# A change to a kernel

A Trainium2 kernel in raw Bass. Each change is traced through the code before it is run; then its result is given, and at the end why.

## The kernel

This version passes the check below. Parts that the changes do not touch are left out, as marked.

~~~python
from contextlib import ExitStack
import numpy as np
import concourse.bass as bass
from concourse import mybir
F32 = mybir.dt.float32
F32R = mybir.dt.float32r
BF16 = mybir.dt.bfloat16
U32 = mybir.dt.uint32
I32 = mybir.dt.int32
ALU = mybir.AluOpType
ACT = mybir.ActivationFunctionType
AX_X = mybir.AxisListType.X
P = 128
# ... lines 14 to 37 left out
AHD = 16
# ... lines 39 to 67 left out
    def sb(self, name, shape, dt=F32):
        return self.ctx.enter_context(self.nc.sbuf_tensor(f"sb_{self.name}_{name}", shape, dt))
    def ps(self, name, shape, dt=F32):
# ... lines 71 to 80 left out
class BlockNorm:
# ... lines 82 to 138 left out
    def turn(self, pe, it, b, k, bank, first=False):
        pe.wait_ge(self.s_xn, it * NB + b + 1)
        if not first:
# ... lines 142 to 152 left out
    def transpose(self, pe, it, psum):
        for b in range(NB):
            for k in range(KD):
                self.turn(pe, it, b, k, psum(b, k), first=True)
# ... lines 157 to 176 left out
        s_c, s_w, s_x, s_k, s_bm = (m.sem(n) for n in ("c_in", "wmod_in", "x_in", "const_in", "bmix_in"))
# ... lines 178 to 264 left out
def gated_recurrence(nc, a, keep):
    x, modf, ident = keep["x"], keep["modf"], keep["ident"]
    with ExitStack() as ctx:
# ... lines 268 to 304 left out
        s_w, s_wm, s_bm = m.sem("w_in"), m.sem("wmix_in"), m.sem("bmix_in")
# ... lines 306 to 320 left out
        with nc.Block() as block:
# ... lines 322 to 333 left out
            def _(act):
# ... lines 335 to 347 left out
                def first(s):
# ... lines 349 to 390 left out
                first(0)
                for s in range(US):
# ... lines 393 to 397 left out
                    if s + 1 < US:
                        first(s + 1)
# ... lines 400 to 599 left out
            def _(pe):
# ... lines 601 to 625 left out
                def mix(n, gs):
# ... lines 627 to 631 left out
                    for g in gs:
                        for k in range(KD):
                            i = nc.tensor.matmul(pso[:, k].rearrange("p (c t) -> p c t", t=CHUNK),
# ... lines 635 to 637 left out
                                                 skip_group_check=True)
# ... lines 639 to 691 left out
def route_tokens(nc, a, keep, t):
    x, modf, ident = keep["x"], keep["modf"], keep["ident"]
    w_in, w_sw = t["w_in"], t["w_sw"]
    TI = NB * TB
    UF = NB * KF
    with ExitStack() as ctx:
# ... lines 698 to 709 left out
        before = m.sb("before", [P, P], BF16)
        ones = m.sb("ones", [P, P], BF16)
        zeros = m.sb("zeros", [P, D])
        score = m.sb("score", [P, TI, EXP])
        top = m.sb("top", [P, TI, 8])
# ... lines 715 to 747 left out
        names = ("w_load ones score scorecp top topi topf pick chosen es es1 gate rank run place placed rowf rowu row "
                 "hmul h gated pair silu hid out og xadd pad padzero table settle")
        (s_w, s_ones, s_score, s_scorecp, s_top, s_topi, s_topf, s_pick, s_chosen, s_es, s_es1, s_gate, s_rank, s_run,
# ... lines 751 to 753 left out
        with nc.Block() as block:
            @block.sync
            def _(sp):
# ... lines 757 to 770 left out
                sp.dma_start(spare.rearrange("(n p) d -> p n d", p=P), zeros[:].unsqueeze(1).broadcast_to([P, SPARE, D])
                             ).then_inc(s_padzero, 16)
            @block.gpsimd
            def _(pool):
                pool.dma_start(before[:], a["before"]).then_inc(s_b, 16)
                pool.wait_ge(s_w, 16 * 9)
                with pool.Fori(0, NBLK) as it:
# ... lines 778 to 789 left out
                    for n in range(TI):
                        for c in range(2):
                            pool.indirect_dma_start(t["sorted"], bass.IndirectOffsetOnAxis(ap=rowu[:, n, c:c + 1], axis=0),
# ... lines 793 to 800 left out
                for e in range(EXP):
                    pool.indirect_dma_start(t["sorted"], bass.IndirectOffsetOnAxis(ap=padu[:, e:e + 1], axis=0),
                                            zeros[:], None).then_inc(s_padded, 16)
# ... lines 804 to 806 left out
            def _(act):
# ... lines 808 to 810 left out
                def step(it, ahead):
                    nc.scalar.preload_act_table_set(LN_SET)
                    act.wait_ge(s_top, it + 1)
                    nc.scalar.activation(gate[:], top[:, :, 0:2], ACT.Exp, scale=-1.0).then_inc(s_es, 1)
# ... lines 815 to 829 left out
            def _(dve):
                nc.vector.memset(ones[:], 1.0).then_inc(s_ones, 1)
                nc.vector.memset(zeros[:], 0.0).then_inc(s_ones, 2)
# ... lines 833 to 835 left out
                def step(it, ahead):
# ... lines 837 to 842 left out
                    for n in range(TI):
                        i = nc.vector.max(top[:, n], score[:, n])
                    i.then_inc(s_top, 1)
                    dve.wait_ge(s_top, u)
                    nc.vector.memset(norm.settle[:], 0.0)
                    for n in range(TI):
                        i = nc.vector.max_index(topi[:, n], top[:, n], score[:, n])
# ... lines 850 to 887 left out
                    for c in range(2):
                        i = nc.vector.tensor_reduce(rowf[:, :, c:c + 1], place[:, c], AX_X, ALU.add)
# ... lines 890 to 930 left out
                one(nc.vector.tensor_reduce(blocks[:], over[:], AX_X, ALU.add))
# ... lines 932 to 937 left out
                one(nc.vector.tensor_reduce(bexp[:], past[:, 0], AX_X, ALU.add))
                one(nc.vector.tensor_reduce(brow[:, 0], past[:, 1], AX_X, ALU.add))
# ... lines 940 to 956 left out
                one(nc.vector.tensor_reduce(moved[:], above[:, 1], AX_X, ALU.add))
                one(nc.vector.tensor_tensor(moved[:], flat, moved[:], ALU.subtract))
                one(nc.vector.tensor_copy(t["row"][:].rearrange("p i n c -> p (i n c)"), moved[:]))
            @block.tensor
            def _(pe):
# ... lines 962 to 965 left out
                def step(it, ahead):
# ... lines 967 to 983 left out
                    def ranks():
                        pe.wait_ge(s_chosen, it + 1)
                        nc.tensor.matmul(psr[:, 0:TI * EXP], before[:], chosen[:].rearrange("p t e -> p (t e)"),
                                         start=True, stop=False, skip_group_check=True)
                        for n in range(TI - 1):
                            nc.tensor.matmul(psr[:, (n + 1) * EXP:TI * EXP].rearrange("p (t e) -> p t e", e=EXP), ones[:],
                                             chosen[:, n:n + 1].broadcast_to([P, TI - 1 - n, EXP]), start=False,
                                             stop=False, skip_group_check=True)
                        for n in range(TI):
                            i = nc.tensor.matmul(psr[:, TI * EXP:(TI + 1) * EXP], ones[:], chosen[:, n], start=False,
                                                 stop=(n == TI - 1), skip_group_check=True)
                        i.then_inc(s_rank, 1)
                    def down(b):
# ... lines 997 to 999 left out
                        for f in range(KF):
                            if ahead and b:
                                norm.turn(pe, it + 1, f // KD, f % KD, pst[:])
                            for n in range(TB):
                                i = nc.tensor.matmul(pso[:, n], hid[:, b, f, n * P:(n + 1) * P], w_out[:, f],
                                                     start=(f == 0 and n % 2 == 0), stop=(f == KF - 1 and n % 2 == 1),
                                                     skip_group_check=True)
# ... lines 1007 to 1131 left out
                    for f in range(KF):
                        i = nc.tensor.transpose(psh[:, f * P:(f + 1) * P], hid[:, k % 2, f * P:(f + 1) * P], ident[:])
                    i.then_inc(s_hturned, 1)
                def down(base, k):
                    e = pe.value_load(t["block_expert"][0:1, bass.ds(base + k, 1)], min_val=0, max_val=EXP)
                    pe.wait_ge(s_hidT, base + k + 1)
                    if k:
                        pe.wait_ge(s_res, base + k)
                    else:
                        pe.wait_ge(s_wo, 16 * (EXP + 1))
                    for f in range(KF):
                        i = nc.tensor.matmul(pso[:, 0:D], hidT[:, k % 2, f * P:(f + 1) * P],
                                             w_out[:, bass.ds(e, 1), f].rearrange("p a f -> p (a f)"),
                                             start=(f == 0), stop=(f == KF - 1))
                    i.then_inc(s_out, 1)
                pe.wait_ge(t["w_here"], 16 * 2 * EXP)
                turn(0, 0)
                turn(0, 1)
                up(0, 0)
                def step(base, k):
                    turn_hidden(base, k - 1)
                    if not (isinstance(base, int) and k + 1 >= XBLOCKS):
                        turn(base, k + 1)
                    up(base, k)
                    down(base, k - 1)
                pipeline(pe, step)
                turn_hidden(0, XBLOCKS - 1)
                down(0, XBLOCKS - 1)
        m.clear()
def windowed_attention(nc, a, keep):
    x, modf, ident, row, results = keep["x"], keep["modf"], keep["ident"], keep["row"], keep["results"]
    SC = float(AHD) ** -0.5
    RINGS = 3
    PLAIN, TURNED = 4, 2
    PARTS = 12
    GOT = 4
    with ExitStack() as ctx:
        m = Pool(nc, ctx, "win")
        got = m.sb("got", [P, GOT, 2, D])
        total = m.sb("total", [P, 2, D])
        stats = m.sb("stats", [P, 2, 6])
        mv = m.sb("mv", [P, 2, 2])
        lnv = m.sb("lnv", [P, 2])
        rstd = m.sb("rstd", [P, 2])
        nmr = m.sb("nmr", [P, 2])
        xn = m.sb("xn", [P, 2, D])
        hT = m.sb("hT", [P, 2, KD, P])
        wq = m.sb("wq", [P, KD, AG * P])
        wk = m.sb("wk", [P, KD, P])
        wv = m.sb("wv", [P, KD, AKV * AHD])
        wo = m.sb("wo", [P, AG, D])
        wog = m.sb("wog", [P, NB, AG, D])
        kbias = m.sb("kbias", [P, 1])
        share = m.sb("share", [P, P])
        mask = m.sb("mask", [P, 4, P], BF16)
        identb = m.sb("identb", [P, P], BF16)
        kT = m.sb("kT", [P, NT, P])
        v = m.sb("v", [P, NT, AKV, 2, AHD])
        q = m.sb("q", [P, RINGS, AG, P])
        qm = m.sb("qm", [P, 2, AG, P])
# ... lines 1192 to 1197 stand in the diff
        pst = m.ps("pst", [P, TURNED, 512])
        pso = m.ps("pso", [P, 512])
        psm = m.ps("psm", [P, 512])
        (s_w, s_pad, s_wog, s_sum, s_gated, s_in, s_st, s_mv, s_ln, s_rstd, s_nmr, s_xn, s_tr, s_hT, s_qp, s_q, s_kvp,
         s_k, s_v, s_s, s_top, s_tt, s_qm, s_sT, s_e, s_pv, s_raw, s_share, s_logs, s_inv, s_oT, s_out, s_x) = (
            m.sem(n) for n in ("w_in pad gated_wo sum gated in stats mv lnv rstd nmr xn tr hT qp q kvp k v scores top topT "
                               "qm scoresT exp pv raw share logs inv oT out xadd").split())
        s_got = [keep["soft"].sem(f"win_got{n}") for n in range(GOT)]
        s_masks = keep["soft"].sem("win_masks_in")
        SLOTS_PER_UNIT = AH // 2
        def where(u):
            return u // TPB, u % TPB
        def key_tiles(u):
            b, t = where(u)
            return [n for n in (u - 1, u, u + 1) if 0 <= n - b * TPB < TPB]
        def groups_before(u):
            return sum(len(key_tiles(n)) for n in range(u))
        def in_order(n):
            k, j = n // 2, n % 2
            return k // 2, k % 2 * 2 + j
        def steps(step):
            for s in range(-2, NT + 2):
                step(s)
        with nc.Block() as block:
            @block.sync
            def _(sp):
                sp.dma_start(wq[:], a["att_wq"].rearrange("(k p) n -> p k n", p=P)).then_inc(s_w, 16)
                sp.dma_start(wk[:], a["att_wk"].rearrange("(k p) n -> p k n", p=P)).then_inc(s_w, 16)
                sp.dma_start(wv[:], a["att_wv"].rearrange("(k p) n -> p k n", p=P)).then_inc(s_w, 16)
# ... lines 1227 to 1232 stand in the diff
                    b, t = where(u)
                    if u >= GOT:
                        pool.wait_ge(s_sum, u - GOT + 1)
                    for c in range(2):
                        pool.indirect_dma_start(got[:, u % GOT, c], None, results, bass.IndirectOffsetOnAxis(
                            ap=row[:, t // TB, b * TB + t % TB, c:c + 1], axis=0)).then_inc(s_got[u % GOT], 16)
                def combine(u):
                    b, t = where(u)
                    pool.wait_ge(s_got[u % GOT], (u // GOT + 1) * 32)
                    if u >= 2:
                        pool.wait_ge(s_in, u - 1)
                    nc.gpsimd.tensor_tensor(total[:, u % 2], got[:, u % GOT, 0], got[:, u % GOT, 1], ALU.add).then_inc(s_sum, 1)
                    pool.wait_ge(s_sum, u + 1)
                    nc.gpsimd.tensor_tensor(total[:, u % 2], total[:, u % 2], keep["gates"][:, 0, 1, b], ALU.mult
                                            ).then_inc(s_gated, 1)
                    pool.wait_ge(s_gated, u + 1)
                    nc.gpsimd.tensor_tensor(x[:, u], x[:, u], total[:, u % 2], ALU.add).then_inc(s_in, 1)
                gather(0)
                gather(1)
                nc.gpsimd.memset(top[:], 0.0).then_inc(s_pad, 1)
                combine(0)
                gather(2)
                combine(1)
                for dst, name in ((mask, "win_mask"), (identb, "ident")):
                    pool.dma_start(dst[:], a[name]).then_inc(s_masks, 16)
                nc.gpsimd.memset(v[:, :, :, 1], 1.0).then_inc(s_pad, 1)
                gather(3)
                for u in range(2, NT):
                    combine(u)
                    if u + 2 < NT:
                        gather(u + 2)
            @block.scalar
            def _(act):
                def deviation(u):
                    act.wait_ge(s_mv, u + 1)
                    nc.scalar.activation(lnv[:, u % 2:u % 2 + 1], mv[:, u % 2, 1:2], ACT.Ln,
                                         bias=keep["eps"][:, 0:1]).then_inc(s_ln, 1)
                    act.wait_ge(s_ln, u + 1)
                    nc.scalar.activation(rstd[:, u % 2:u % 2 + 1], lnv[:, u % 2:u % 2 + 1], ACT.Exp, scale=-0.5
                                         ).then_inc(s_rstd, 1)
                def normalise(u):
                    act.wait_ge(s_nmr, u + 1)
                    if u >= 2:
                        act.wait_ge(s_tr, u - 1)
                    nc.scalar.activation(xn[:, u % 2], x[:, u], ACT.Identity, scale=rstd[:, u % 2:u % 2 + 1],
                                         bias=nmr[:, u % 2:u % 2 + 1]).then_inc(s_xn, 1)
                def modulate(u):
                    b, _ = where(u)
                    act.wait_ge(s_tr, u + 1)
                    if u >= 2:
                        act.wait_ge(s_kvp, u - 1)
                    for k in range(KD):
                        n = NB * k + b
                        i = nc.scalar.activation(hT[:, u % 2, k], psm[:, k * P:(k + 1) * P], ACT.Identity,
                                                 scale=modf[:, 1, SCALE_A, n:n + 1], bias=modf[:, 1, SHIFT_A, n:n + 1])
                    i.then_inc(s_hT, 1)
                def copy_queries(u):
                    act.wait_ge(s_qp, u + 1)
                    if u >= RINGS:
                        act.wait_ge(s_s, (u - RINGS + 1) * AH)
# ... lines 1293 to 1298 left out
                        if n >= PARTS:
                            act.wait_ge(s_pv, (n - PARTS) // 4 + 1)
                        nc.scalar.activation(pT[:, n % PARTS], pst[:, n % TURNED], ACT.Exp, scale=SC).then_inc(s_e, 1)
                def copy_output(u):
                    act.wait_ge(s_pv, groups_before(u + 1))
                    if u:
                        act.wait_ge(s_share, u)
                        act.wait_ge(s_oT, u)
                    nc.scalar.copy(raw[:], pso[:]).then_inc(s_raw, 1)
                def invert_sums(u):
                    act.wait_ge(s_share, u + 1)
                    if u:
                        act.wait_ge(s_oT, u)
                    nc.scalar.activation(inverse[:], psm[:], ACT.Ln).then_inc(s_logs, 1)
                    act.wait_ge(s_logs, u + 1)
                    nc.scalar.activation(inverse[:], inverse[:], ACT.Exp, scale=-1.0).then_inc(s_inv, 1)
                def step(s):
                    for k in range(SLOTS_PER_UNIT):
                        if 0 <= s - 1 < NT and 0 <= k - 2 < 2 * len(key_tiles(s - 1)):
                            exps(s - 1, k - 2)
                        if k == 2 and 0 <= s - 2 < NT:
                            invert_sums(s - 2)
                        if k == 0 and s + 2 < NT:
                            normalise(s + 2)
                        if k == 1 and 0 <= s - 2 < NT:
                            copy_output(s - 2)
                        if k == 1 and s + 2 < NT:
                            modulate(s + 2)
                        if k == 3 and s + 2 < NT:
                            copy_queries(s + 2)
                        if k == 6 and s + 3 < NT:
                            deviation(s + 3)
                nc.scalar.preload_act_table_set(LN_SET)
                deviation(0)
                steps(step)
            @block.vector
            def _(dve):
                def statistics(u):
                    dve.wait_ge(s_in, u + 1)
                    nc.vector.bn_stats(stats[:, u % 2], x[:, u]).then_inc(s_st, 1)
                    dve.wait_ge(s_st, u + 1)
                    if u >= 2:
                        dve.wait_ge(s_ln, u - 1)
                    nc.vector.bn_aggr(mv[:, u % 2], stats[:, u % 2]).then_inc(s_mv, 1)
                def offsets(u):
                    dve.wait_ge(s_rstd, u + 1)
                    dve.wait_ge(s_mv, u + 1)
                    if u >= 2:
                        dve.wait_ge(s_xn, u - 1)
                    nc.vector.scalar_tensor_tensor(out=nmr[:, u % 2:u % 2 + 1], in0=mv[:, u % 2, 0:1], scalar=-1.0,
                                                   in1=rstd[:, u % 2:u % 2 + 1], op0=ALU.mult, op1=ALU.mult).then_inc(s_nmr, 1)
                def copy_keys(u):
                    dve.wait_ge(s_kvp, u + 1)
                    nc.vector.tensor_scalar(kT[:, u], psm[:, 0:P], kbias[:, 0:1], None, ALU.add).then_inc(s_k, 1)
                    nc.vector.tensor_copy(v[:, u, :, 0], psm[:, P:P + AKV * AHD].rearrange("p (c d) -> p c d", c=AKV)
                                          ).then_inc(s_v, 1)
                def maxima(u, k):
                    keys = len(key_tiles(u)) * P
                    n = u * AH + 2 * k
                    g, c = in_order(2 * k)
# ... lines 1359 to 1366 stand in the diff
                        dve.wait_ge(s_sT, groups_before(u - 1) * 4)
                    nc.vector.tensor_tensor(qm[:, u % 2].rearrange("p g n -> p (g n)"), psm[:],
                                            q[:, u % RINGS].rearrange("p g n -> p (g n)"), ALU.add).then_inc(s_qm, 1)
                def divide(u):
                    dve.wait_ge(s_inv, u + 1)
                    if u:
                        dve.wait_ge(s_out, u)
                    nc.vector.tensor_tensor(oT[:].rearrange("p g n -> p (g n)"), raw[:], inverse[:], ALU.mult).then_inc(s_oT, 1)
                def add_output(u):
                    dve.wait_ge(s_out, u + 1)
                    nc.vector.tensor_tensor(x[:, u], psm[:, 0:D], x[:, u], ALU.add).then_inc(s_x, 1)
                def step(s):
                    for k in range(SLOTS_PER_UNIT):
                        if 0 <= s < NT:
                            maxima(s, k)
                        if k == 0 and 0 <= s - 1 < NT:
                            place_maxima(s - 1)
                        if k == 2 and 0 <= s - 2 < NT:
                            divide(s - 2)
                        if k == 4 and 0 <= s - 2 < NT:
                            add_output(s - 2)
                        if k == 5 and s + 2 < NT:
                            copy_keys(s + 2)
                        if k == 6 and s + 3 < NT:
                            statistics(s + 3)
                        if k == 7 and s + 3 < NT:
# ... lines 1393 to 1399 stand in the diff
                dve.wait_ge(s_pad, 2)
                steps(step)
            @block.tensor
            def _(pe):
                def turn_input(u):
                    pe.wait_ge(s_xn, u + 1)
                    if u:
                        pe.wait_ge(s_v, u)
                    if u >= 3:
                        pe.wait_ge(s_qm, u - 2)
                    for k in range(KD):
                        i = nc.tensor.transpose(psm[:, k * P:(k + 1) * P], xn[:, u % 2, k * P:(k + 1) * P], ident[:])
                    i.then_inc(s_tr, 1)
                def project_queries(u):
                    pe.wait_ge(s_hT, u + 1)
                    if u >= 4:
                        pe.wait_ge(s_logs, u - 3)
                    for g in range(AG):
                        for k in range(KD):
                            i = nc.tensor.matmul(psm[:, g * P:(g + 1) * P], wq[:, k, g * P:(g + 1) * P], hT[:, u % 2, k],
                                                 start=(k == 0), stop=(k == KD - 1))
                    i.then_inc(s_qp, 1)
                def project_keys(u):
                    pe.wait_ge(s_q, u + 1)
                    if u >= 4:
                        pe.wait_ge(s_x, u - 3)
                    for k in range(KD):
                        nc.tensor.matmul(psm[:, 0:P], wk[:, k], hT[:, u % 2, k], start=(k == 0), stop=(k == KD - 1))
                    for k in range(KD):
# ... lines 1429 to 1449 stand in the diff
                        n = groups_before(u) * 4 + 2 * k + j
                        if n >= TURNED:
                            pe.wait_ge(s_e, n - TURNED + 1)
                        if key != u:
                            kind = 2 if key < u else 3
                            nc.tensor.matmul(pst[:, n % TURNED].rearrange("p (g n) -> p g n", g=AG), identb[:],
                                             mask[:, kind:kind + 1].broadcast_to([P, AG, P]), start=True, stop=False,
                                             skip_group_check=True)
                def scores(u, k, j):
                    keys = key_tiles(u)
                    if k == 0 and j == 0:
                        pe.wait_ge(s_k, keys[-1] + 1)
                        pe.wait_ge(s_q, u + 1)
                    n = u * AH + 2 * k + j
                    g, c = in_order(2 * k + j)
# ... lines 1465 to 1471 stand in the diff
                        pe.wait_ge(s_qm, u + 1)
                    n = groups_before(u) * 4 + 2 * k + j
                    c = ((2 * k + j) % 4 + 2) % 4
                    rows = slice(c * 32, (c + 1) * 32)
                    nc.tensor.matmul(pst[:, n % TURNED], kT[rows, key], qm[rows, u % 2].rearrange("p g n -> p (g n)"),
                                     start=(key == u), stop=True, skip_group_check=True).then_inc(s_sT, 1)
                def turn_maxima(u):
                    pe.wait_ge(s_top, (u + 1) * AH // 2)
                    if u + 2 < NT:
                        pe.wait_ge(s_v, u + 3)
                    else:
                        pe.wait_ge(s_x, u - 1)
                    for g in range(AG):
                        i = nc.tensor.transpose(psm[:, g * P:(g + 1) * P], top[:, u % 2, g], ident[:])
                    i.then_inc(s_tt, 1)
                def values(u, n):
                    keys = key_tiles(u)
                    base = groups_before(u) + n
                    pe.wait_ge(s_e, (base + 1) * 4)
                    if n == 0 and u:
                        pe.wait_ge(s_raw, u)
                    for p in range(AKV):
                        c = (p + 2) % 4
                        rows = slice(c * 32, (c + 1) * 32)
                        i = nc.tensor.matmul(pso[rows, :], v[:, keys[n], c].rearrange("p s d -> p (s d)"),
                                             pT[:, (base * 4 + p) % PARTS], start=(n == 0), stop=(n == len(keys) - 1),
                                             skip_group_check=True)
                    i.then_inc(s_pv, 1)
                def share_sums(u):
                    pe.wait_ge(s_raw, u + 1)
                    if u + 4 < NT:
                        pe.wait_ge(s_hT, u + 5)
                    if u + 1 < NT:
                        pe.wait_ge(s_qm, u + 2)
                    else:
                        pe.wait_ge(s_x, u)
                    nc.tensor.matmul(psm[:], share[:], raw[:], start=True, stop=True).then_inc(s_share, 1)
                def project_out(u):
                    b, _ = where(u)
                    pe.wait_ge(s_oT, u + 1)
                    if u + 4 < NT:
                        pe.wait_ge(s_q, u + 5)
                    for g in range(AG):
                        i = nc.tensor.matmul(psm[:, 0:D], oT[:, g], wog[:, b, g], start=(g == 0), stop=(g == AG - 1))
                    i.then_inc(s_out, 1)
                def step(s):
# ... lines 1518 to 1524 stand in the diff
                            if 0 <= s < NT:
                                scores(s, k, j)
                            if turned:
                                scores_turned(s - 1, k - 2, j)
                        if k == 0 and 0 <= s - 1 < NT:
                            turn_maxima(s - 1)
                        if k == 0 and 0 <= s - 2 < NT and len(key_tiles(s - 2)) == 3:
                            values(s - 2, 2)
                        if k == 1 and s + 2 < NT:
                            turn_input(s + 2)
                        if k == 2 and 0 <= s - 2 < NT:
                            share_sums(s - 2)
                        if k == 3 and s + 2 < NT:
                            project_queries(s + 2)
                        if k == 4 and 0 <= s - 2 < NT:
                            project_out(s - 2)
                        if k == 4 and 0 <= s - 1 < NT:
                            values(s - 1, 0)
                        if k == 5 and s + 2 < NT:
# ... lines 1544 to 1550 stand in the diff
                steps(step)
        m.clear()
def local_attention(nc, a, keep, S, layer):
    ident, x, y, xs_b = keep["ident"], keep["x"], S["y"], S["xs_b"]
    w, wo, scl, angles, mask, identb = (S[n] for n in ("w", "wo", "scl", "angles", "mask", "identb"))
    L, sem = layer, S["loc"]
    TILES = TPB * NB
    F = L * TILES
    with ExitStack() as ctx:
        m = Pool(nc, ctx, f"loc{layer}")
        stats = m.sb("stats", [P, 2, 6])
        mv = m.sb("mv", [P, 2, 2])
        lnv = m.sb("lnv", [P, 2])
        rstd = m.sb("rstd", [P, 2])
        nmr = m.sb("nmr", [P, 2])
        xn = m.sb("xn", [P, 2, D])
        tc = m.sb("tc", [P, 2, 2, LHD])
        ts = m.sb("ts", [P, 2, 2, LHD])
        hT = m.sb("hT", [P, NB, KD, P + 1])
        sq = m.sb("sq", [P, 2 * INNER])
        ss = m.sb("ss", [P, NB, 2 * LH])
        rn = m.sb("rn", [P, NB, 2 * LH])
        t1 = m.sb("t1", [P, NB, 2 * INNER])
        t2 = m.sb("t2", [P, 2 * INNER])
        v = m.sb("v", [P, NB, 2, INNER])
        qT = m.sb("qT", [P, NB, KI, P])
        kT = m.sb("kT", [P, NB, KI, 2, P])
        top = m.sb("top", [P, 2, 4])
        nb = m.sb("nb", [P, 2, 4])
        sc8 = m.sb("sc8", [P, NB, LH])
        rs = m.sb("rs", [P, NB, LH])
        ri = m.sb("ri", [P, NB, LH])
        spread = m.sb("spread", [P, INNER])
        pr = m.sb("pr", [P, 2, 4, 2 * P])
        pT = m.sb("pT", [P, 2, 8, P])
        riT = m.sb("riT", [P, INNER])
        oT = m.sb("oT", [P, INNER])
        psa = m.ps("psa", [P, 3, 512])
        psw = m.ps("psw", [P, 2, 2, 512])
        pso = m.ps("pso", [P, 512])
        s_angles = [sem[f"angles_in{n}"] for n in range(RING)]
        s_carry = sem["carry"]
        (s_w, s_k8, s_masks, s_pad, s_st, s_mv, s_ln, s_rstd, s_nmr, s_xn, s_ym, s_in, s_tab, s_hTp, s_hT, s_q,
         s_k, s_v, s_vcp, s_t1, s_t2, s_krot, s_krope, s_rope, s_sq, s_ss, s_ssm, s_lnss, s_rn, s_sc8, s_ksc) = (
            sem[n] for n in ("w_in", "scale_in", "masks_in", "pad", "stats", "mv", "lnv", "rstd", "nmr", "xn", "ymul", "in",
                             "tab", "hTp", "hT", "q", "k", "v", "vcp", "t1", "t2", "krot", "krope", "rope", "sq", "ss", "ssm",
                             "lnss", "rn", "sc8", "ksc"))
        (s_qTp, s_kTp, s_qT, s_kT, s_s, s_top, s_nb, s_e, s_tp, s_pTa, s_pTb, s_pv, s_ri, s_spread, s_riTp, s_riT, s_oT,
         s_out, s_y, s_xs) = (
            sem[n] for n in ("qTp", "kTp", "qT", "kT", "scores", "top", "nb", "exp", "tp", "pTa", "pTb", "pv", "ri", "spread",
                             "riTp", "riT", "oT", "out", "y", "shifted"))
        def at(i):
            return i // NB, i % NB, i // NB + i % NB * TPB
        def slot(j):
            return j % 2
        def rotated(t):
            return t.rearrange("p (h d) -> p h d", h=LH)
        with nc.Block() as block:
            @block.sync
            def _(sp):
                def load_angles(j):
# ... lines 1612 to 1630 left out
            def _(pool):
# ... lines 1632 to 1660 left out
                if L == 0:
                    for dst, name in ((mask, "loc_mask"), (identb, "ident")):
# ... lines 1663 to 1775 left out
            def _(dve):
# ... lines 1777 to 1819 left out
                def sum_squares(i):
                    j, b, _ = at(i)
                    dve.wait_ge(s_sq, F + i + 1)
                    nc.vector.tensor_reduce(ss[:, b], sq[:].rearrange("p (h d) -> p h d", d=LHD), AX_X,
# ... lines 1824 to 1839 left out
                def maxima(i, hf):
                    j, b, _ = at(i)
                    n = 2 * (F + i) + hf
                    dve.wait_ge(s_s, n + 1)
                    nc.vector.tensor_reduce(top[:, hf], psw[:, hf].rearrange("p a (h n) -> p (a h) n", h=2), AX_X,
                                            ALU.max).then_inc(s_top, 1)
                    dve.wait_ge(s_top, n + 1)
                    dve.wait_ge(s_sc8, F + i + 1)
                    nc.vector.scalar_tensor_tensor(
                        out=nb[:, hf].rearrange("p (r s) -> p r s", r=2),
                        in0=top[:, hf].rearrange("p (r s) -> p r s", r=2), scalar=-1.0,
# ... lines 1851 to 1901 left out
            def _(pe):
# ... lines 1903 to 1932 left out
                def masks(i):
                    j, b, _ = at(i)
                    if i:
                        pe.wait_ge(s_riT, F + i)
                    form = 0 if j == 0 else 2 - (j + 1) % 2
                    for hf in range(2):
                        for i2 in range(2):
                            nc.tensor.matmul(psw[:, hf, i2].rearrange("p (h n) -> p h n", h=2), identb[:],
                                             mask[:, form:form + 1].broadcast_to([P, 2, 2 * P]),
                                             start=True, stop=False, skip_group_check=True)
                def scores(i):
# ... lines 1944 to 1946 left out
                    for hf in range(2):
                        for h in range(2):
                            for i2 in range(2):
                                hh, r = hf * 4 + h * 2 + i2, i2 * LHD
                                t = nc.tensor.matmul(psw[:, hf, i2, h * 256:(h + 1) * 256], qT[r:r + LHD, b, hh // 2],
                                                     kT[r:r + LHD, b, hh // 2].rearrange("p s n -> p (s n)"), start=False,
                                                     stop=(h == 1), skip_group_check=True)
                        t.then_inc(s_s, 1)
# ... lines 1955 to 1967 left out
                def values(i, hf):
# ... lines 1969 to 1974 left out
                    for pair in range(2):
                        c = hf * 2 + pair
                        for kb in range(2):
                            for half in range(2):
                                rows = slice(half * LHD, (half + 1) * LHD)
                                t = nc.tensor.matmul(pso[rows, c * P:(c + 1) * P],
                                                     v[:, b, kb, (2 * c + half) * LHD:(2 * c + half + 1) * LHD],
                                                     pT[:, hf, (half * 2 + pair) * 2 + kb],
                                                     start=(c == 0 and kb == 0), stop=(c == KI - 1 and kb == 1),
                                                     skip_group_check=True)
# ... lines 1985 to 2001 left out
                for i in range(TILES):
                    masks(i)
# ... lines 2004 to 2020 left out
def load_attention_weights(sp, a, S, layer):
    sem = S["loc"]
# ... lines 2023 to 2026 left out
    full, s_w = (KH - 1) * P, S["mlp"]["w_in"]
# ... lines 2028 to 2032 left out
def gated_mlp(nc, a, keep, S, layer):
# ... lines 2034 to 2036 left out
    with ExitStack() as ctx:
# ... lines 2038 to 2046 left out
        s_w, s_pair, s_gl, s_hid, s_out, s_yo, s_y, s_gate, s_fin, s_store = (
            sem[n] for n in ("w_in", "pair", "gelu", "hid", "out", "yo", "y", "gated", "final", "stored"))
# ... lines 2049 to 2055 left out
        with nc.Block() as block:
# ... lines 2057 to 2143 left out
            def _(pe):
                def turn(it, b, first=False):
                    for k in range(KD):
                        norm.turn(pe, it, b, k, pst[:, k], first=first)
                turn(I0, 0, first=True)
                pe.wait_ge(s_w, (L + 1) * 80)
                pe.wait_ge(norm.s_hT, norm.ready(I0, 0))
                turn(I0, 1, first=True)
                for j in range(NBLK):
                    it, ahead = I0 + j, j + 1 < NBLK
                    def up(q):
# ... lines 2155 to 2163 left out
                        for i2, k in turns:
                            at = i2 * HIGH if f == KH - 1 else 0
                            i = nc.tensor.matmul(ps[at:at + M, q % 2, i2], w1[:, k, i2 * HID + f * P:i2 * HID + f * P + M],
                                                 hT[:, b, k], start=(k == 0), stop=(k == KD - 1), skip_group_check=True)
                        i.then_inc(s_pair, 1)
                    def down(b):
# ... lines 2170 to 2172 left out
                        for f in range(KH):
                            M = P if f < KH - 1 else HTAIL
                            for t in range(TB):
                                i = nc.tensor.matmul(pso[:, t], hid[0:M, b, f, t * P:(t + 1) * P], w2[0:M, f],
                                                     start=(f == 0 and t % 2 == 0), stop=(f == KH - 1 and t % 2 == 1),
                                                     skip_group_check=True)
# ... lines 2179 to 2188 left out
def local_stack(nc, a, keep):
    with ExitStack() as ctx:
        m = Pool(nc, ctx, "stk")
        S = {
# ... lines 2193 to 2195 left out
            "mask": m.sb("mask", [P, 3, 2 * P], BF16),
            "identb": m.sb("identb", [P, P], BF16),
# ... lines 2198 to 2205 left out
        attention = ("w_in carry scale_in angles_in0 angles_in1 angles_in2 angles_in3 pad stats mv lnv rstd nmr xn ymul in tab hTp hT q k v vcp t1 t2 krot krope rope sq "
                     "ss ssm lnss rn sc8 ksc qTp kTp qT kT scores top nb exp tp pTa pTb pv ri spread riTp riT oT out y shifted")
        S["loc"] = {name: m.sem(f"loc_{name}") for name in attention.split()}
        S["loc"]["masks_in"] = keep["soft"].sem("loc_masks_in")
        S["mlp"] = {name: m.sem(f"mlp_{name}") for name in "w_in pair gelu hid out yo y gated final stored".split()}
# ... lines 2211 to 2238 left out
            "row": m.sb("row", [P, NBLK, NB * TB, 2], U32),
# ... lines 2240 to 2264 left out
def lay_out(inputs):
    c = np.ascontiguousarray
# ... lines 2267 to 2272 left out
    out["bmix_col"] = c(np.asarray(inputs["L0_attn_b_mix"]).reshape(KD, P).T)
    out["shared_in"] = c(np.asarray(inputs["L0_ffn_w_in_shared_FD"]).T)
    out["shared_sw"] = c(np.asarray(inputs["L0_ffn_w_swiglu_FD"]).T)
    out["shared_out"] = c(np.asarray(inputs["L0_ffn_w_out_shared_DF"]).T)
    out["number"] = np.arange(EXP, dtype=np.float32)
    out["region"] = (np.arange(EXP) * REGION).astype(np.float32)
    out["iota"] = np.arange(P, dtype=np.float32)[:, None]
    out["steps"] = (np.arange(NB * TPB) * P).astype(np.float32)
    out["block_no"] = np.arange(XBLOCKS, dtype=np.float32)
    out["before"] = np.triu(np.ones((P, P), np.float32), 1)
    out["ident"] = np.eye(P, dtype=np.float32)
    out["keepmask"] = (np.arange(BLK) % CHUNK != 0).astype(np.float32)
    wq = np.zeros((D, AG, AKV, 32), np.float32)
    wq[..., 0:AHD] = np.asarray(inputs["L1_attn_Wq"]).T.reshape(D, AKV, AG, AHD).transpose(0, 2, 1, 3)
    out["att_wq"] = wq.reshape(D, AG * P)
    wk = np.zeros((D, AKV, 32), np.float32)
    wk[..., 0:AHD] = np.asarray(inputs["L1_attn_Wk"]).T.reshape(D, AKV, AHD)
    out["att_wk"] = wk.reshape(D, P)
    out["att_wv"] = c(np.asarray(inputs["L1_attn_Wv"]).T)
    wo = np.zeros((AG, AKV, 32, D), np.float32)
    wo[:, :, 0:AHD] = np.asarray(inputs["L1_attn_Wo"]).T.reshape(AKV, AG, AHD, D).transpose(1, 0, 2, 3)
    out["att_wo"] = wo.reshape(AG * P, D)
    out.update(shape_constants())
    out["wqkv"] = c(inputs["L1_ffn_wqkv"])
    out["loc_wo"] = c(inputs["L1_ffn_wo"])
    out["qk_scale"] = np.stack([np.asarray(inputs["L1_ffn_q_scale"]), np.asarray(inputs["L1_ffn_k_scale"])], axis=1)
    out["w1"] = c(inputs["L1_ffn_w1"])
    out["w2"] = c(inputs["L1_ffn_w2"])
    out["b2"] = c(inputs["L1_ffn_b2"])
    col = np.zeros((DEPTH, 2 * KD + 2 * KH, P), np.float32)
    col[:, 0:KD] = np.asarray(inputs["L1_ffn_ln_g"]).reshape(DEPTH, KD, P)
    col[:, KD:2 * KD] = np.asarray(inputs["L1_ffn_ln_b"]).reshape(DEPTH, KD, P)
    b1 = np.asarray(inputs["L1_ffn_b1"])
    for half in range(2):
        part = np.zeros((DEPTH, KH * P), np.float32)
        part[:, :HID] = b1[:, half * HID:(half + 1) * HID]
        if half:
            part[:, HID - HTAIL + HIGH:HID + HIGH] = part[:, HID - HTAIL:HID].copy()
        col[:, 2 * KD + half * KH:2 * KD + (half + 1) * KH] = part.reshape(DEPTH, KH, P)
    out["mlp_col"] = c(col.transpose(0, 2, 1))
    return out
def shape_constants():
    far = np.float32(-1e30)
    q, key = np.arange(P)[:, None], np.arange(P)[None, :]
    before = np.where(key >= q, 0, far)
    after = np.where(key <= q, 0, far)
    never = np.full((P, P), far)
    win = np.stack((before, after, before.T, after.T), axis=1)
    lane = np.arange(P) % 32
    loc = np.stack([np.concatenate(pair, axis=1) for pair in ((after, never), (after, before), (before, after))], axis=1)
    half = np.arange(0, LHD, 2, dtype=np.float32)
    inv_freq = np.float32(1.0) / np.float32(10000.0) ** (half / np.float32(LHD))
    t = np.arange(SEQ, dtype=np.float32)
    freqs = t[:, None] * inv_freq[None]
    base = (half + np.float32(0.4 * LHD)) / np.float32(1.4 * LHD)
    scale = (base[None].astype(np.float64) ** ((t - SEQ // 2) / 64.0)[:, None])
    cosf, sinf = np.cos(freqs.astype(np.float64)), np.sin(freqs.astype(np.float64))
    cos, sin = np.zeros((SEQ, 2, LHD)), np.zeros((SEQ, 2, LHD))
    for i, s in enumerate((scale, 1 / scale)):
        cos[:, i] = np.concatenate([cosf * s, cosf * s], axis=1)
# ... lines 2333 to 2339 stand in the diff
    }
def kernel(**inputs):
    import concourse.bacc as bacc
    from concourse.bass_utils import run_bass_kernel_spmd
    nc = bacc.Bacc("TRN2", target_bir_lowering=False, num_devices=1)
    arrays = {f"in_{name}": value for name, value in lay_out(inputs).items()}
    aps = {name[3:]: nc.dram_tensor(name, value.shape, mybir.dt.from_np(value.dtype), kind="ExternalInput").ap()
           for name, value in arrays.items()}
    aps["y"] = nc.dram_tensor("out_y", (NB * SEQ, D), F32, kind="ExternalOutput").ap()
    build_program(nc, aps)
    result = run_bass_kernel_spmd(nc, [arrays], core_ids=[0])
    return result.results[0]["out_y"].reshape(NB, SEQ, D)
~~~

## The check

Each version is built for the chip and then run in the instruction-level simulator with its race detector on. The run must end, and the outputs must be finite and agree with the reference within bounds. A version can fail by a data race, a semaphore race, a deadlock, NaN or inf, wrong values, a read of memory that it has not written, or a refusal by the build. The simulator fills memory that was never written with NaN and refuses most reads of bytes that still belong to an earlier tile.

## Change 1, to the kernel above

~~~diff
--- before.py
+++ after.py
@@ -1192,6 +1192,8 @@
         top = m.sb("top", [P, 2, AG, P])
         pT = m.sb("pT", [P, PARTS, AG * P])
         raw = m.sb("raw", [P, AG * P])
+        masked = m.sb("masked", [P, 2, 2, 3 * P])
+        around = m.sb("around", [P, 3 * P])
         inverse = m.sb("inverse", [P, AG * P])
         oT = m.sb("oT", [P, AG, P])
         pss = m.ps("pss", [P, PLAIN, 512])
@@ -1227,6 +1229,7 @@
                 sp.dma_start(kbias[:], a["key_bias"]).then_inc(s_w, 16)
                 sp.dma_start(wo[:], a["att_wo"].rearrange("(g p) n -> p g n", p=P)).then_inc(s_w, 16)
                 sp.dma_start(share[:], a["share"]).then_inc(s_w, 16)
+                sp.dma_start(around[:], a["win_around"]).then_inc(s_w, 16)
             @block.gpsimd
             def _(pool):
                 def gather(u):
@@ -1359,8 +1362,15 @@
                     dve.wait_ge(s_s, n + 2)
                     if u >= 2 and k == 0:
                         dve.wait_ge(s_tt, u - 1)
-                    nc.vector.tensor_reduce(top[:, u % 2, g, c * 32 + AHD:c * 32 + AHD + 33:32],
-                                            pss[:, n % PLAIN:n % PLAIN + 2, 0:keys], AX_X, ALU.max).then_inc(s_top, 1)
+                    first, pair = 0 if where(u)[1] else P, n // 2
+                    if pair >= 2:
+                        dve.wait_ge(s_top, pair - 1)
+                    for j in range(2):
+                        lane = (c + j) * 32 + AHD
+                        i = nc.vector.tensor_tensor_reduce(masked[:, pair % 2, j, 0:keys], pss[:, (n + j) % PLAIN, 0:keys],
+                                                           around[:, first:first + keys], 1.0, -3e38, ALU.add, ALU.max,
+                                                           top[:, u % 2, g, lane:lane + 1])
+                    i.then_inc(s_top, 1)
                 def place_maxima(u):
                     dve.wait_ge(s_tt, u + 1)
                     if u >= 2:
@@ -1393,7 +1403,7 @@
                             offsets(s + 3)
                 statistics(0)
                 offsets(0)
-                dve.wait_ge(s_w, 96)
+                dve.wait_ge(s_w, 112)
                 for b in range(NB):
                     nc.vector.tensor_tensor(wog[:, b], wo[:], keep["gates"][:, 1, 0, b:b + 1].broadcast_to([P, AG, D]),
                                             ALU.mult).then_inc(s_wog, 1)
@@ -1429,21 +1439,11 @@
                         i = nc.tensor.matmul(psm[:, P:P + AKV * AHD], hT[:, u % 2, k], wv[:, k],
                                              start=(k == 0), stop=(k == KD - 1))
                     i.then_inc(s_kvp, 1)
-                def masks(u, k):
-                    keys = key_tiles(u)
+                def maxima_done(u, k):
                     for j in range(2):
                         n = u * AH + 2 * k + j
                         if n >= PLAIN:
                             pe.wait_ge(s_top, (n - PLAIN) // 2 + 1)
-                        if len(keys) == 3:
-                            nc.tensor.matmul(pss[:, n % PLAIN].rearrange("p (a n) -> p a n", a=2)[:, :, 0:P], identb[:],
-                                             mask[:, 0:2], start=True, stop=False, skip_group_check=True)
-                        elif keys[0] == u:
-                            nc.tensor.matmul(pss[:, n % PLAIN, P:2 * P], identb[:], mask[:, 1], start=True, stop=False,
-                                             skip_group_check=True)
-                        else:
-                            nc.tensor.matmul(pss[:, n % PLAIN, 0:P], identb[:], mask[:, 0], start=True, stop=False,
-                                             skip_group_check=True)
                 def masks_turned(u, k):
                     key = key_tiles(u)[k // 2]
                     for j in range(2):
@@ -1465,7 +1465,7 @@
                     rows = slice(c * 32, (c + 1) * 32)
                     nc.tensor.matmul(pss[:, n % PLAIN, 0:len(keys) * P], q[rows, u % RINGS, g],
                                      kT[rows, keys[0]:keys[-1] + 1].rearrange("p a n -> p (a n)"),
-                                     start=False, stop=True, skip_group_check=True).then_inc(s_s, 1)
+                                     start=True, stop=True, skip_group_check=True).then_inc(s_s, 1)
                 def scores_turned(u, k, j):
                     key = key_tiles(u)[k // 2]
                     if k == 0 and j == 0:
@@ -1518,7 +1518,7 @@
                     for k in range(SLOTS_PER_UNIT):
                         turned = 0 <= s - 1 < NT and 0 <= k - 2 < 2 * len(key_tiles(s - 1))
                         if 0 <= s < NT:
-                            masks(s, k)
+                            maxima_done(s, k)
                         if turned:
                             masks_turned(s - 1, k - 2)
                         for j in range(2):
@@ -1544,7 +1544,7 @@
                             project_keys(s + 2)
                         if k == 6 and 0 <= s - 1 < NT:
                             values(s - 1, 1)
-                pe.wait_ge(s_w, 96)
+                pe.wait_ge(s_w, 112)
                 pe.wait_ge(s_pad, 2)
                 pe.wait_ge(s_masks, 32)
                 pe.wait_ge(s_wog, 2)
@@ -2333,7 +2333,8 @@
         sin[:, i] = np.concatenate([-sinf * s, sinf * s], axis=1)
     tile = lambda x: np.ascontiguousarray(x.reshape(TPB, P, 2, LHD).transpose(1, 0, 2, 3).astype(np.float32))
     return {
-        "win_mask": np.ascontiguousarray(win), "loc_mask": np.ascontiguousarray(loc),
+        "win_mask": np.ascontiguousarray(win),
+        "win_around": np.concatenate((before, np.zeros((P, P), np.float32), after), axis=1).astype(np.float32), "loc_mask": np.ascontiguousarray(loc),
         "key_bias": np.where(lane == AHD, -1, 0).astype(np.float32)[:, None],
         "share": ((np.arange(P)[:, None] // 32 == np.arange(P)[None] // 32) & (lane[:, None] == AHD)).astype(np.float32),
         "angles": np.ascontiguousarray(np.stack([tile(cos), tile(sin)], axis=2)),
~~~

### Trace

1. The diff, in order.
 - New SBUF `masked` [P,2,2,3P] and `around` [P,3P].
 - `sp` gains a seventh DMA on `s_w`, filling `around` from `a["win_around"]`.
 - `maxima` drops one `tensor_reduce` over two `pss` banks for two `tensor_tensor_reduce`, each reading one `pss` bank and `around`, and writing `masked` and one column of `top`; one `s_top` increment per pair stays, with a new wait on `s_top`.
 - Two `s_w` waits go from 96 to 112 (DVE, PE).
 - `masks` becomes `maxima_done`: its matmuls into `pss` go, its wait on `s_top` stays.
 - `scores` goes to `start=True`; the call in `step` is renamed.
 - `shape_constants` gains `win_around`.

2. Space. `masked` adds 2·2·384·4 = 6144 B per partition and `around` 384·4 = 1536 B, together 7680 B. The widths of several kept buffers and NT stand on left-out lines, so a total cannot be formed. The largest printed item, `pT`, with AG = 4, is 12·512·4 = 24576 B. The Trainium skill (SBUF) puts about 208 KiB per partition at a kernel's disposal. No printed line shows the limit near; a small doubt stays.

3. Does `s_w` count correctly? The printed increments are `wq`, `wk`, `wv`, `kbias`, `wo`, `share`: 6·16 = 96, which agrees with the old constant. With `around` it is 7·16 = 112. A wait for 112 is the full total, so no subset of the DMAs can meet it. A surviving wait for 96 would be met by different subsets; both printed waits on this semaphore change, and no other printed line of this function waits on it. The DVE's wait stands before `steps(step)`, hence before the first `maxima`, so `around` has landed by then. `statistics(0)` and `offsets(0)` ahead of it touch none of these weights.

4. Who supplies `win_around`? `lay_out` does `out.update(shape_constants())`, and `kernel` makes a DRAM tensor for every item, so `a["win_around"]` exists. Its pieces are [128,128] each, joined on axis 1 to [128,384] fp32, the shape of `around`. `.astype(np.float32)` keeps the `sp` DMA free of a cast, which the skill's DMA page allows only on the GpSimd queue. The name `before` is still bound in that function.

5. Are the mask values those of the removed matmuls? The old three-key form viewed a 512-wide bank as two halves of 256 and wrote 0:128 of each: columns 0:128 got `mask[:, 0]` (`before`), columns 256:384 got `mask[:, 1]` (`after`). `around` holds `before`, zeros, `after` at the same columns. First tile of a batch: `where(u)[1]` is 0, `first` = 128, keys = 256, slice 128:384 is zeros, `after`; the old code put `mask[:, 1]` at P:2P. Last tile: `first` = 0, slice 0:256 is `before`, zeros; the old code put `mask[:, 0]` at 0:P. All three agree. `far` is -1e30, finite after the add, and -3e38 as the initial maximum is below it and finite in fp32.

6. Do the scores still start cleanly? Without the mask matmul, `start=False` would have added onto old bits; `start=True` clears the bank's bits and overwrites. Each score is one matmul into one bank, `n % 4`, so no second group in that bank loses its bits. Columns 0:keys are written, and the DVE reads exactly 0:keys, so stale columns beyond are not read. Distinct row groups: c = n % 4 for `in_order(2*k + j)`, and bank = n % 4, so neighbouring row tiles write different banks.

7. Can PE overwrite a bank while the DVE reads it? `maxima_done` keeps `pe.wait_ge(s_top, (n - PLAIN) // 2 + 1)`. For n = 4: wait 1, which pair 0 (banks 0, 1) gives. n = 5: wait 1. n = 6: wait 2, pair 1 with banks 2, 3. AH is 16, since eight slots of two heads make a unit; u = 5, k = 3 gives n = 86, 87: wait 42, pair 41, whose heads were 82, 83. It is called before both `scores` of the slot. The increment now sits on the second of two instructions. The skill's PSUM page calls the VectorE queue strict FIFO, while its VectorE page warns that data visibility to a following same-engine read is another matter. Here the consumer waits on the second instruction's completion, and the first writes no byte that the second reads. The queue is strict FIFO by the PSUM page, so the first's PSUM read is over as well.

8. Could `masked` be rewritten too soon? `pair = n // 2`, slot `pair % 2`. Pair 0 and pair 1 take slots 0 and 1 without a wait. Pair 2 waits `s_top >= 1`, given by pair 0, the last user of slot 0. Pair 43 waits for 42, given by pair 41. Within a pair j picks disjoint halves. The wait is on increments the same queue issued earlier, two pairs back, so it cannot block for ever.

9. Indices into `top`: c from `in_order(2*k)` is 0 or 2, so lanes are c·32+16 and (c+1)·32+16, as in the old stepped slice. For c = 2: 80 and 112, inside 128. Reuse of `top[:, u % 2]` still waits `s_tt >= u - 1` at k = 0, ahead of both instructions. `turn_maxima` waits `(u + 1) * AH // 2`, eight per unit; one increment per pair still gives eight. The remaining lanes of `top` come from the Pool memset, ordered by `dve.wait_ge(s_pad, 2)`.

10. Operand legality. One tensor input is in PSUM, the other in SBUF, so the skill's one-PSUM-input limit holds. Output and accumulator are in SBUF, fp32; all start at partition 0, so no quadrant mismatch arises. Shapes are [P, keys] on all three. The argument order is scale 1.0, start value -3e38, `add`, `max`, then the [P,1] destination; the Trainium skill does not give this builder's signature, the one point left to the build.

11. Waits lost with the removed block: only matmuls went; the `s_masks` wait remains for `masks_turned`, which still reads `mask` and `identb`. DVE's wait on `s_s` at n + 2 still covers both banks of a pair.

12. Weighing. The riskiest new access is the reuse of `masked` and of the `pss` banks under one increment per pair; `dve.wait_ge(s_top, pair - 1)` and the kept PE wait close it. Values, start flags and counts agree. The residue is the unseen space total and the instruction's signature. The forecast is a pass.

Verdict before the run: it passes the check (chance of passing: 85 in 100).

### Result

The version passed the check. It also gave the right result on a Trainium2 chip.

## Why change 1 passed

A near version failed with a data race:

~~~text
RaceCondition: Single-core race (core 0)
WRITE(sb_win_masked) without proper synchronization with prior op WRITE(sb_win_masked) which is DVE instruction #1529, but this WRITE is only synchronized with DVE instructions through #1527.
[cut]
~~~

From that version to this one:

~~~diff
--- before.py
+++ after.py
@@ -1193,5 +1193,5 @@
         pT = m.sb("pT", [P, PARTS, AG * P])
         raw = m.sb("raw", [P, AG * P])
-        masked = m.sb("masked", [P, 2, 3 * P])
+        masked = m.sb("masked", [P, 2, 2, 3 * P])
         around = m.sb("around", [P, 3 * P])
         inverse = m.sb("inverse", [P, AG * P])
@@ -1363,8 +1363,10 @@
                     if u >= 2 and k == 0:
                         dve.wait_ge(s_tt, u - 1)
-                    first = 0 if where(u)[1] else P
+                    first, pair = 0 if where(u)[1] else P, n // 2
+                    if pair >= 2:
+                        dve.wait_ge(s_top, pair - 1)
                     for j in range(2):
                         lane = (c + j) * 32 + AHD
-                        i = nc.vector.tensor_tensor_reduce(masked[:, j, 0:keys], pss[:, (n + j) % PLAIN, 0:keys],
+                        i = nc.vector.tensor_tensor_reduce(masked[:, pair % 2, j, 0:keys], pss[:, (n + j) % PLAIN, 0:keys],
                                                            around[:, first:first + keys], 1.0, -3e38, ALU.add, ALU.max,
                                                            top[:, u % 2, g, lane:lane + 1])
~~~

The easiest place to break was `masked`, the scratch output of each `tensor_tensor_reduce`. The near version had `masked[:, j, 0:keys]`, so every pair of heads rewrote the bytes of the pair just before. Its run reports WRITE(sb_win_masked) against a prior WRITE by DVE instruction #1529, synchronized only through #1527. The message does not name the pairs; likely they are neighbours.

The code shows why the order stopped short. Pair p waits `dve.wait_ge(s_s, n + 2)`. Before those scores the PE waited `pe.wait_ge(s_top, (n - PLAIN) // 2 + 1)`; with n = 2p that is p - 1, an increment given by pair p - 2. Pair p - 1 is not covered.

The passing version writes `masked[:, pair % 2, j, 0:keys]`, so the previous user of the bytes is pair p - 2, and `dve.wait_ge(s_top, pair - 1)` waits directly for that pair's increment. Pairs 0 and 1 take fresh slots. The second slot is what moves reuse back to a covered pair. Two slots without the added wait: not run.

The deciding rule is the checker's, from the message: two DVE writes to the same bytes need a synchronized order. No printed line reads `masked`, so harm on a chip from the near version is doubtful; it was not run there.

The trace in hindsight. Step 8 decided it: pair 2 waits for 1 and pair 43 for 42, each given by the last user of the slot; both recount correctly. Step 7's counts also hold: n = 86 waits for 42, given by pair 41 with heads 82 and 83. 

Step 8 did not notice that the `s_s` wait already reaches pair p - 2 through the PE. Steps 7 and 9 took AH = 16 by inference, since its definition is not printed.

The pass settles the two open doubts, the space total in step 2 and the operand order of `tensor_tensor_reduce` in step 10. The separate chip run gave the right result there too.

To carry over. When a reduction is replaced by an instruction that also writes a full-size scratch tile, count how many pairs back the engine's waits reach and give the scratch enough slots that its reuse falls on a covered pair, even if nothing reads it.
